# Deformable convolution, two expert layers and neighbourhood attention over image tokens

A Trainium2 kernel in raw Bass, and a series of changes to it. Each change is traced through the code, then its result is given.

The kernel handles 32 tiles of 128 pixels (four image rows each). `slots` gives the vector, scalar and tensor engines one shared order of parts, so that convolution, routing, experts, projections and attention of different tiles overlap. The pool engine gathers sampled patches for seven of the eight deformable groups into `got`, and the eighth is built from `tent` and `made` with matmuls. Attention forms its scores in PSUM banks `N[0]` and `N[1]`, normalises them in `prob`, turns them into `PT`, multiplies by the value windows in `vwin`, and collects per-head outputs in `OT` for the projection. `Steps` semaphores count named steps per turn and `Landed` semaphores count DMA completions; waits on them, and on plain semaphores such as `setup`, order the uses of shared buffers.

## The inputs

The reference program's inputs, by name, type and shape:

~~~text
x: float32 [4, 32, 32, 128]
L0_conv_v_w: float32 [128, 256]
L0_conv_v_b: float32 [256]
L0_conv_qd_w: float32 [128, 144]
L0_conv_qd_b: float32 [144]
L0_conv_qs_w: float32 [128, 72]
L0_conv_qw_w: float32 [128, 72]
L0_conv_qw_b: float32 [72]
L0_conv_out_w: float32 [256, 128]
L0_conv_out_b: float32 [128]
L0_conv_prior: float32 [1, 1, 1, 1, 9, 2]
L0_conv_dscale: float32 [1, 1, 1, 8, 1, 1]
L0_ffn_gate_w: float32 [128, 8]
L0_ffn_gate_b: float32 [8]
L0_ffn_w1: float32 [8, 128, 512]
L0_ffn_b1: float32 [8, 512]
L0_ffn_w2: float32 [8, 512, 128]
L0_ffn_b2: float32 [8, 128]
L1_conv_Wqkv: float32 [128, 384]
L1_conv_bqkv: float32 [384]
L1_conv_rpb: float32 [8, 13, 13]
L1_conv_Wproj: float32 [128, 128]
L1_conv_bproj: float32 [128]
L1_ffn_gate_w: float32 [128, 8]
L1_ffn_gate_b: float32 [8]
L1_ffn_w1: float32 [8, 128, 512]
L1_ffn_b1: float32 [8, 512]
L1_ffn_w2: float32 [8, 512, 128]
L1_ffn_b2: float32 [8, 128]
~~~

## The kernel

This version passes the check below. Parts that the changes do not touch are left out, as marked.

~~~python
from contextlib import ExitStack
import numpy as np
import concourse.bass as bass
from concourse import mybir
ALU = mybir.AluOpType
ACT = mybir.ActivationFunctionType
AX = mybir.AxisListType
F32 = mybir.dt.float32
I32 = mybir.dt.int32
U32 = mybir.dt.uint32
P = 128
B, H, W, D = 4, 32, 32, 128
TILE_ROWS = P // W
TB = H // TILE_ROWS
NT = B * TB
G, C, K = 8, 32, 9
GK = G * K
CORNERS = 4
DG = G - 1
NQ = DG
QJ = K
PATCH = CORNERS * C
PADM = W + 1
PATCHES = H * W + PADM
MAX_SCALE = 6.0
CORNER_AT = [0, 1, W, W + 1]
VW, OFFW = G * C, GK * 4
E, F = 8, 512
FC = F // P
CAPACITY = -(-5 * B * H * W // (4 * E))
BIGGEST = float(np.finfo(np.float32).max)
NH, HD, WIN = 8, 16, 7
BLK = 4
NB = W // BLK
KW = BLK + WIN - 1
KK = KW * KW
HALO = WIN // 2
PH = H + 2 * HALO
RING = 1
QRING = 4
LEAD = TB + 1
PLEAD = 2
SRING = 4
MADE = 3
PLACES = ("norm", "turn", "offsets", "places", "corners")
class Steps:
    def __init__(self, sem, names):
        self.sem, self.names, self.at = sem, names.split(), 0
    def begin(self, eng, begun=0):
        eng.sem_inc(self.sem, (2 + begun) * len(self.names))
    def step(self, name):
        assert self.names[self.at] == name, (self.names[self.at], name)
        self.at = (self.at + 1) % len(self.names)
        return self.sem, 1
    def done(self, name, turn):
        return self.sem, turn * len(self.names) + (2 * len(self.names) + self.names.index(name) + 1)
    def all(self, turn):
        return self.done(self.names[-1], turn)
class Landed:
    def __init__(self, sem, dmas=1, ahead=1):
        self.sem, self.dmas, self.ahead = sem, dmas, ahead
    def begin(self, eng, begun=0):
        eng.sem_inc(self.sem, 16 * self.dmas * (self.ahead + begun))
    def one(self):
        return self.sem, 16
    def through(self, turn):
        return self.sem, turn * (16 * self.dmas) + (1 + self.ahead) * 16 * self.dmas
def build(nc, x, v_w, v_b, qd_w, qd_b, qs_w, qw_w, qw_b, out_w, out_b, prior, dscale,
# ... lines 69 to 71 left out
    with ctx:
        def sb(name, shape, dt=F32):
            return ctx.enter_context(nc.sbuf_tensor(name, shape, dt))
        def sem(name):
            return ctx.enter_context(nc.semaphore(name))
        def bank(name):
            return ctx.enter_context(nc.psum_tensor(name, [P, 512], F32))
        patches = nc.dram_tensor("patches", (B * G * PATCHES, PATCH), F32, kind="Internal").ap()
        vpad = nc.dram_tensor("vpad", (B * PH, PH, D), F32, kind="Internal").ap()
        X = sb("X", [P, NT, D])
# ... lines 82 to 86 left out
        iota = sb("iota", [P, W])
        heads = sb("heads", [P, NH])
        dec = sb("dec", [P, E])
        wv = sb("wv", [D, VW])
# ... lines 91 to 105 left out
        bv = sb("bv", [P, D])
        wp = sb("wp", [P, NH, D])
        bias = sb("bias", [P, 3, 3, KK])
        rank = sb("rank", [P, SRING, GK], U32)
        wq = sb("wq", [P, SRING, GK * CORNERS])
        spot = sb("spot", [P, SRING, 3, K])
        st_p, mv_p = sb("st_p", [P, NT, 6]), sb("mv_p", [P, NT, 2])
        rs_p = sb("rs_p", [P, NT])
        got = sb("got", [P, NQ, QJ * PATCH])
        ranks = sb("ranks", [P, NQ, QJ], U32)
        tent = sb("tent", [P, 2, K, W])
        made = sb("made", [P, MADE, H * W])
# ... lines 118 to 123 left out
        xn_m = [sb(f"xn_m{n}", [P, D]) for n in range(2)]
        xt_m = [sb(f"xt_m{n}", [D, P]) for n in range(2)]
        route_b = [sb(f"route{n}", [P, 7, E]) for n in range(2)]
        small = [sb(f"small{n}", [P, 6]) for n in range(2)]
        gate_T = [sb(f"gate_T{n}", [E, P]) for n in range(2)]
        share = [sb(f"share{n}", [P, D]) for n in range(2)]
        hid = sb("hid", [P, 2, FC, P])
        acc = sb("acc", [P, D])
        fin = sb("fin", [P, 3, D])
        QT = sb("QT", [P, QRING, NB, BLK * BLK])
        KT = sb("KT", [P, RING * PH, PH])
        vt = sb("vt", [P, D])
        soft = sb("soft", [P, 4, NB])
        turns = sb("turns", [P, 1024])
        qbd = turns[:, :].rearrange("p (j h q) -> p j h q", j=NB, h=NH)
        spread = turns[:, :].rearrange("p (c q) -> p c q", c=TB)
        PT = sb("PT", [P, NB, P])[:, :, :]
        OT = sb("OT", [P, NH, P])[:, :, :]
        vwin = sb("vwin", [P, NB, D])[:, :, :]
        prob = sb("prob", [P, NB, KK])[:, :, :]
        arena = sb("arena", [P, 4 * D + VW + OFFW + 17 * GK])
        cut = [0]
        def part(n):
            cut[0] += n
            return arena[:, cut[0] - n:cut[0]]
        xn_p, xt_p = part(D), part(P)
        xn_o, xt_o = part(D), part(P)
        vsb, osb = part(VW), part(OFFW)
        sg = part(GK)
        pp, fl, fr, fr0, tmp = (part(2 * GK) for _ in range(5))
        wlin = part(4 * GK)
        wyw = part(2 * GK)
        pint = wyw.bitcast(I32)
        first_xn = got[:, 3, :].rearrange("p (t d) -> p t d", t=LEAD)
        first_xt = got[:, 4, :].rearrange("p (t d) -> p t d", t=LEAD)
        first_vs = got[:, 1:3, :].rearrange("p q f -> p (q f)").rearrange("p (t f) -> p t f", f=VW)
        zeros = got[:, 0, 0:PATCHES]
        Z = [bank("Z0"), bank("Z1")]
        Y = [bank("Y0"), bank("Y1")]
        M = bank("M")
        N = [bank("N0"), bank("N1")]
        CV = bank("CV")
        RB = [CV, M]
        ALL = [*Z, *Y, M, *N, CV]
# ... lines 168 to 179 left out
        y_out = Landed(sem("y_out"))
        got_q = [Landed(sem(f"got_{q}"), QJ, ahead=0) for q in range(NQ)]
        setup = sem("setup")
        val_v = Steps(sem("val_v"), "xn vals dense")
# ... lines 184 to 197 left out
        gath_g = Steps(sem("gath_g"), "c0 c1")
        conv_v = Steps(sem("conv_v"), " ".join(f"m{q} r{q}" for q in range(NQ)) + " add")
        conv_t = Steps(sem("conv_t"), "T proj")
        conv_s = Steps(sem("conv_s"), "T")
# ... lines 202 to 210 left out
        qkv_t = Steps(sem("qkv_t"), "xT qkv")
        att_v = Steps(sem("att_v"), "qbd s0 s1 max neg rsum norm o1 add")
        att_s = Steps(sem("att_s"), "exp p0 p1 o0")
        att_t = Steps(sem("att_t"), "s0 s1 p0 p1 o proj")
        passed = sem("passed")
        block = ctx.enter_context(nc.Block())
        def slots(eng, conv, route, experts, close, qkv, attend, values, places, dense):
            def slot(i, u1, u0, u0_before, ends, qk, att, e1, val=True, place=True, final=False):
# ... lines 219 to 221 left out
                def beside_second(e):
# ... lines 223 to 229 left out
                    if e == 1:
# ... lines 231 to 233 left out
                        if e1:
                            route("gate_T", 1, i - 4)
                        dense("make", i, range(0, 2))
                    if e == 2:
                        if qk:
# ... lines 239 to 241 left out
                        if e1:
                            route("share", 1, i - 4)
                        dense("sum", i, range(0, 2), i - 4 if att else None)
                        dense("make", i, range(2, 4))
                    if e == 3:
                        if ends:
                            route("turn", 0, i - 1, u0_before)
                        if qk:
                            qkv("norm", i - 2)
                        dense("sum", i, range(2, 4))
                        dense("make", i, range(4, 5))
                        if placed:
                            places("places", i - 1 + PLEAD)
                    if e == 4:
                        if ends:
                            route("logits", 0, i - 1, u0_before)
                        if qk:
                            qkv("turn", i - 2)
                        if placed:
                            places("corners", i - 1 + PLEAD)
                        if val:
                            values("norm", i + LEAD)
                        if place:
                            places("norm", i + PLEAD)
                        dense("sum", i, range(4, 5))
                        dense("make", i, range(5, 7))
                    if e == 5:
                        if ends:
                            route("gate", 0, i - 1)
                        if qk:
                            qkv("project", i - 2)
                        dense("sum", i, range(5, 7))
                        dense("make", i, range(7, 9))
                    if e == 6:
                        if ends:
                            route("gate_T", 0, i - 1)
                        conv(0, i)
                        dense("sum", i, range(7, 9))
                        dense("copy", i)
                    if e == 7:
                        if ends:
                            route("share", 0, i - 1)
                        conv(1, i)
                        dense("look", i)
# ... lines 286 to 466 left out
        CONSTS = PLACE_CONSTS = 0
        @block.sync
        def _(sp):
# ... lines 470 to 476 left out
            for dst, src in first:
                sp.dma_start(dst, src, allow_slow_non_contiguous=True).then_inc(first_in, 16)
            place_loads = [
                (ob[:, 0:2 * GK], qd_b.partition_broadcast(P)),
# ... lines 481 to 486 left out
            for dst, src in place_loads:
                sp.dma_start(dst, src, allow_slow_non_contiguous=True).then_inc(place_in, 16)
            PLACE_CONSTS = 16 * len(place_loads)
            sp.wait_ge(zeros_set, 1)
# ... lines 491 to 522 left out
            for dst, src in loads:
                sp.dma_start(dst, src, allow_slow_non_contiguous=True).then_inc(const_in, 16)
            CONSTS = 16 * len(loads)
            for qi in range(BLK):
# ... lines 527 to 554 left out
            windows = bass.AP(tensor=vpad.tensor, offset=0, ap=[
                [PH * D, B * PH], [D, KW], [BLK * D, NB], [1, D]])
            def load_window(t, stored):
                sp.wait_ge(*v_out.through(stored))
                sp.wait_ge(*att_t.done("o", t - 1))
                r = (t // TB) * PH + (t % TB) * TILE_ROWS
                for a in range(KW):
                    sp.dma_start(vwin[a * KW:(a + 1) * KW, :, :],
                                 windows[bass.ds(r + a, 1), :, :, :].rearrange("o c j d -> (o c) j d"))\
                        .then_inc(*v_in.one())
            yv = out.rearrange("b h w d -> (b h w) d")
            def store_out(t, u):
                sp.wait_ge(*exp_v.all(u))
                sp.dma_start(yv[bass.ds(t * P, P), :], X[:, bass.ds(t, 1), :].rearrange("p o d -> p (o d)"))\
                    .then_inc(*y_out.one())
            def slot(i, u1, qk, att, e1, val=True):
                if qk:
                    store_v(i - 2)
# ... lines 573 to 580 left out
            with sp.Fori(4, NT - LEAD) as i:
                slot(i, i * 2 - 5, True, True, True)
            with sp.Fori(NT - LEAD, NT) as i:
                slot(i, i * 2 - 5, True, True, True, val=False)
            u = 2 * NT - 5
            store_v(NT - 2)
            load_window(NT - 3, NT - 2)
            store_v(NT - 1)
            load_window(NT - 2, NT - 1)
            store_out(NT - 4, u + 1)
            load_window(NT - 1, NT - 1)
            for k in range(3):
                store_out(NT - 3 + k, u + 2 + k)
            sp.wait_ge(*y_out.through(NT - 1))
        @block.gpsimd
        def _(pool):
            gath_g.begin(pool)
            pool.memset(zeros, 0.0).then_inc(zeros_set, 1)
            pool.wait_ge(edges_out, 16 * 6)
            pool.wait_ge(first_out, 16 * CORNERS * LEAD)
            parts = (range(0, NQ - 1), range(NQ - 1, NQ))
            for b in range(B):
                if b > 0:
                    pool.wait_ge(*values_out.through(b * TB + TB - 1))
                table = patches[0:(b + 1) * G * PATCHES, :]
                with pool.Fori(b * TB, (b + 1) * TB) as t:
                    pool.wait_ge(*place_v.done("rank", t))
                    for k, groups in enumerate(parts):
                        if k == 1:
                            pool.wait_ge(*conv_v.done(f"r{NQ - 1}", t - 1))
                        j0, j1 = groups[0] * QJ, (groups[-1] + 1) * QJ
                        rt = rank[:, bass.ds(t % SRING, 1), j0:j1].rearrange("p o j -> p (o j)")
                        pool.tensor_copy(ranks[:, groups[0]:groups[-1] + 1, :].rearrange("p q j -> p (q j)"), rt)\
                            .then_inc(*gath_g.step(f"c{k}"))
                        pool.wait_ge(*gath_g.done(f"c{k}", t))
                        for q in groups:
                            pool.wait_ge(*conv_v.done(f"r{q}", t - 1))
                            pool.sem_inc(passed, 1)
                            for j in range(QJ):
# ... lines 620 to 622 left out
                                ).then_inc(*got_q[q].one())
                    for q in parts[0]:
                        pool.wait_ge(*got_q[q].through(t))
        @block.vector
        def _(v):
# ... lines 628 to 631 left out
            def values(part, t, before=None):
                d, s = val_v.done, val_v.step
                if part == "norm":
                    xt = X[:, bass.ds(t, 1), :].rearrange("p o d -> p (o d)")
                    v.wait_ge(*val_t.done("xT", t - 1))
                    v.tensor_scalar(xn_p, xt, mv_p[:, bass.ds(t, 1), 0:1].rearrange("p o a -> p (o a)"),
                                    rs_p[:, bass.ds(t, 1)], ALU.subtract, ALU.mult).then_inc(*s("xn"))
                if part == "values":
                    v.wait_ge(*val_t.done("vals", t))
                    v.wait_ge(*values_out.through(t - 1))
                    v.tensor_tensor(vsb, CV[:, P:P + VW],
                                    vb[:, :], ALU.add).then_inc(*s("vals"))
                    v.tensor_tensor(v_dense[:, bass.ds(t, 1), :].rearrange("p o f -> p (o f)"),
                                    CV[:, P + DG * C:P + VW], vb[:, DG * C:VW], ALU.add).then_inc(*s("dense"))
# ... lines 646 to 724 left out
            def dense(part, t, ks=(), before=None):
                d, s = dense_v.done, dense_v.step
                if part == "apart":
                    sp3 = spot[:, bass.ds(t % SRING, 1), 0:2, :].rearrange("p o a k -> p (o a) k")
                    v.wait_ge(*d("m8", t - 1))
                    v.tensor_tensor(tent[:, :, :, :].rearrange("p a k w -> p (a k) w"),
                                    iota[:, :].unsqueeze(1).to_broadcast([P, 2 * K, W]),
                                    sp3.rearrange("p a k -> p (a k)").unsqueeze(2).to_broadcast([P, 2 * K, W]),
                                    ALU.subtract).then_inc(*s("apart"))
                if part == "weigh":
                    v.wait_ge(*dense_s.done("tent", t))
                    wt = spot[:, bass.ds(t % SRING, 1), 2:3, :].rearrange("p o a k -> p (o a k)")
                    v.tensor_tensor(tent[:, 1, :, :], tent[:, 1, :, :],
                                    wt.unsqueeze(2).to_broadcast([P, K, W]), ALU.mult).then_inc(*s("weigh"))
                if part == "make":
                    for k in ks:
                        v.wait_ge(*(dense_t.done(f"k{k - MADE}", t) if k >= MADE else
                                    dense_t.done(f"k{k - MADE + K}", t - 1)))
                        if k == 0:
                            v.wait_ge(*d("weigh", t))
                        v.tensor_tensor(made[:, k % MADE, :].rearrange("p (y x) -> p y x", y=H),
                                        tent[:, 1, k, :].unsqueeze(2).to_broadcast([P, H, W]),
                                        tent[:, 0, k, :].unsqueeze(1).to_broadcast([P, H, W]), ALU.mult)\
                            .then_inc(*s(f"m{k}"))
# ... lines 749 to 794 left out
            for h in range(NH - 1, -1, -1):
                v.wait_ge(setup, 6 + (NH - 1 - h))
                v.tensor_scalar(wp[:, h, :], wp[:, 0, :], heads[:, h:h + 1], None, ALU.mult).then_inc(setup, 1)
            v.wait_ge(rpb_in, 16 * BLK * BLK)
            bt = bias[:, :, :, :].rearrange("p t j k -> p (t j) k")
            v.tensor_tensor(bt, bt, prob[:, 0:1, :].to_broadcast([P, 9, KK]), ALU.add).then_inc(setup, 1)
            v.wait_ge(setup, 7 + NH)
            def conv(part, t, placed=None):
                d, s = conv_v.done, conv_v.step
# ... lines 804 to 905 left out
            def qkv(part, t, u=None, before=None):
                d, s = qkv_v.done, qkv_v.step
                xt = X[:, bass.ds(t, 1), :].rearrange("p o d -> p (o d)")
                if part == "stats":
                    v.wait_ge(*exp_v.all(u))
                    v.sem_inc(passed, 1)
                    v.bn_stats(st_q[:, :], xt).then_inc(*s("stats"))
                    v.wait_ge(*d("stats", t))
                    v.sem_inc(passed, 1)
                    v.bn_aggr(mv_q[:, :], st_q[:, :]).then_inc(*s("aggr"))
                    v.wait_ge(*d("aggr", t))
                    v.tensor_scalar(sd_q[:, 0:1], mv_q[:, 1:2], 1e-6, None, ALU.add).then_inc(*s("eps"))
                if part == "norm":
                    v.wait_ge(*qkv_s.done("std", t))
                    v.reciprocal(rs_q[:, :], sd_q[:, 1:2]).then_inc(*s("rstd"))
                    v.wait_ge(*d("rstd", t))
                    v.tensor_scalar(xn_q[:, :], xt, mv_q[:, 0:1], rs_q[:, 0:1], ALU.subtract, ALU.mult)\
                        .then_inc(*s("xn"))
                if part == "project":
                    r = t % QRING
                    v.wait_ge(*qkv_t.done("qkv", t))
                    v.tensor_scalar(QT[:, bass.ds(r, 1), :, :].rearrange("p o j (a c) -> p (o a) j c", a=BLK),
                                    M[:, 128:256].rearrange("p (a j c) -> p a j c", a=BLK, j=NB),
                                    bq[:, 0:1], HD ** -0.5, ALU.add, ALU.mult).then_inc(*s("q"))
                    kr = (t // TB) % RING * PH + (t % TB) * TILE_ROWS + HALO
                    v.tensor_scalar(KT[:, bass.ds(kr, TILE_ROWS), HALO:HALO + W],
                                    M[:, 256:384].rearrange("p (a w) -> p a w", a=TILE_ROWS),
                                    bq[:, 1:2], None, ALU.add).then_inc(*s("k"))
                    v.wait_ge(*v_out.through(t - 1))
                    v.tensor_tensor(vt[:, :], M[:, 384:512], bv[:, :], ALU.add).then_inc(*s("v"))
            def attend(part, t, after=None, looked=None):
                d, s = att_v.done, att_v.step
                if part == "queries":
                    v.wait_ge(*att_t.done("s1", t - 1))
                    v.wait_ge(*dense_t.done("look", looked))
                    v.tensor_tensor(qbd, QT[:, bass.ds(t % QRING, 1), :, :].rearrange("p o j q -> p (o j) q")
                                    .unsqueeze(2).to_broadcast([P, NB, NH, BLK * BLK]),
                                    heads[:, :].unsqueeze(1).unsqueeze(3).to_broadcast([P, NB, NH, BLK * BLK]),
                                    ALU.mult).then_inc(*s("qbd"))
                if part == "scores":
                    row = (t % TB + (TB - 1)) // TB + (t % TB + 1) // TB
                    bt = bias[:, bass.ds(row, 1), :, :].rearrange("p o j k -> p (o j) k")
                    for k, blocks in enumerate((((0, 1, 0), (1, 4, 1)), ((4, 7, 1), (7, 8, 2)))):
                        v.wait_ge(*att_t.done(f"s{k}", t))
                        for j0, j1, kind in blocks:
                            a, b = (j0 % 4) * P, (j0 % 4 + j1 - j0) * P
                            ins = v.tensor_tensor(
                                prob[:, j0:j1, :],
                                N[k][:, a:b].rearrange("p (j k) -> p j k", k=P)[:, :, 0:KK],
                                bt[:, kind:kind + 1, :].to_broadcast([P, j1 - j0, KK]), ALU.add)
                        ins.then_inc(*s(f"s{k}"))
                    v.wait_ge(*d("s1", t))
                    v.tensor_reduce(soft[:, 0, :], prob, AX.X, ALU.max).then_inc(*s("max"))
                    v.wait_ge(*d("max", t))
                    v.tensor_scalar(soft[:, 1, :], soft[:, 0, :], -1.0, None, ALU.mult).then_inc(*s("neg"))
                if part == "weights":
                    v.wait_ge(*att_s.done("exp", t))
                    v.reciprocal(soft[:, 3, :], soft[:, 2, :]).then_inc(*s("rsum"))
                    v.wait_ge(*d("rsum", t))
                    v.tensor_tensor(prob, prob, soft[:, 3, :].unsqueeze(2).to_broadcast([P, NB, KK]), ALU.mult)\
                        .then_inc(*s("norm"))
                if part == "values":
                    v.wait_ge(*att_t.done("o", t))
                    v.tensor_copy(OT[:, 4:8, :].rearrange("p h n -> p (h n)"), N[1][:, :]).then_inc(*s("o1"))
                if part == "project":
                    xt = X[:, bass.ds(t, 1), :].rearrange("p o d -> p (o d)")
                    v.wait_ge(*att_t.done("proj", t))
                    v.tensor_tensor(xt, N[0][:, 0:D], xt, ALU.add).then_inc(*s("add"))
            slots(v, conv, route, experts, close, qkv, attend, values, places, dense)
        @block.scalar
        def _(a):
            for s in (first_s, place_s, dense_s, conv_s, *route_s, exp_s, qkv_s, att_s):
                s.begin(a)
            def values(part, t, before=None):
                if part == "turn":
                    a.wait_ge(*val_t.done("xT", t))
                    a.activation(xt_p, CV[:, 0:P], ACT.Copy).then_inc(*val_s.step("xT"))
            def places(part, t, before=None):
                s = place_s.step
                if part == "turn":
                    a.wait_ge(*place_t.done("xT", t))
                    a.activation(xt_o, CV[:, 384:512], ACT.Copy).then_inc(*s("xT"))
                if part == "offsets":
                    a.wait_ge(*place_v.done("offs", t))
                    a.activation(sg, osb[:, 2 * GK:3 * GK], ACT.Exp, scale=-1.0).then_inc(*s("exp"))
            def dense(part, t, ks=(), before=None):
                s = dense_s.step
                if part == "apart":
                    a.wait_ge(*dense_v.done("apart", t))
                    flat = tent[:, :, :, :].rearrange("p a k w -> p (a k w)")
                    a.activation(flat, flat, ACT.Abs).then_inc(*s("abs"))
                    a.wait_ge(*dense_s.done("abs", t))
                    a.activation(flat, flat, ACT.Relu, scale=-1.0, bias=1.0).then_inc(*s("tent"))
                if part == "copy":
                    for k in range(2):
                        a.wait_ge(*dense_t.done("k8", t))
                        a.wait_ge(*dense_t.done("look", t - 1))
                        a.activation(spread[:, 4 * k:4 * k + 4, :].rearrange("p c q -> p (c q)"), N[k][:, :],
                                     ACT.Copy).then_inc(*s(f"s{k}"))
                if part == "look":
                    a.wait_ge(*dense_t.done("look", t))
                    a.wait_ge(*conv_t.done("T", t - 1))
                    a.activation(summed[:, DG * C:VW], N[0][:, 0:C], ACT.Copy).then_inc(*s("out"))
            def measure(t0, t1, first):
                a.wait_ge(measured, first + 2 * (t1 - t0) + 1)
                a.activation(rs_p[:, t0:t1], rs_p[:, t0:t1], ACT.Sqrt).then_inc(measured, 1)
            measure(0, LEAD, 0)
            for t in range(LEAD):
                a.wait_ge(*first_t.done(f"xT{t}", 0))
                a.activation(first_xt[:, t, :], ALL[t % len(ALL)][:, 384:512], ACT.Copy)\
                    .then_inc(*first_s.step(f"xT{t}"))
            for part in PLACES:
# ... lines 1018 to 1022 left out
            def conv(part, t, placed=None):
                if part == "turn":
                    a.wait_ge(*conv_t.done("T", t))
                    a.activation(summed_T[:, :, :].rearrange("p n q -> p (n q)"), CV[:, 0:256], ACT.Copy)\
                        .then_inc(*conv_s.step("T"))
            def route(part, n, t, freed=None, after=None):
                s = route_s[n].step
                if part == "stats":
                    a.wait_ge(*route_v[n].done("eps", t))
                    a.activation(sd_m[:, 1:2], sd_m[:, 0:1], ACT.Sqrt).then_inc(*s("std"))
                if part == "turn":
                    a.wait_ge(*route_t[n].done("xT", t))
                    a.wait_ge(*exp_t.done("z7", freed))
                    a.activation(xt_m[n][:, :], RB[n][:, 0:P], ACT.Copy).then_inc(*s("xT"))
                if part == "logits":
                    a.wait_ge(*route_v[n].done("neg", t))
                    a.activation(route_b[n][:, 6, :], route_b[n][:, 0, :], ACT.Exp, bias=small[n][:, 1:2],
                                 accum_out=small[n][:, 3:4]).then_inc(*s("exp"))
                if part == "gate_T":
                    a.wait_ge(*route_t[n].done("gT", t))
                    a.activation(gate_T[n][:, :], RB[n][0:E, 152:280], ACT.Copy).then_inc(*s("gT"))
                if part == "share":
                    a.wait_ge(*route_t[n].done("b2", t))
                    a.activation(share[n][:, :], RB[n][:, 280:408], ACT.Copy).then_inc(*s("b2"))
            def experts(u, n, t, beside):
                def relu(e):
                    a.wait_ge(*exp_t.done(f"z{e}", u))
                    a.wait_ge(*(exp_t.done(f"y{e - 2}", u) if e >= 2 else exp_t.done(f"y{e + 6}", u - 1)))
                    for c in range(FC):
                        ins = a.activation(hid[:, e % 2, c, :], Z[e % 2][:, c * P:(c + 1) * P], ACT.Relu,
                                           bias=b1[n][:, e * FC + c:e * FC + c + 1])
                    ins.then_inc(*exp_s.step(f"h{e}"))
                relu(0)
                for e in range(E):
# ... lines 1057 to 1059 left out
            def close(u, n, t):
                pass
            def qkv(part, t, u=None, before=None):
                s = qkv_s.step
                if part == "stats":
                    a.wait_ge(*qkv_v.done("eps", t))
                    a.activation(sd_q[:, 1:2], sd_q[:, 0:1], ACT.Sqrt).then_inc(*s("std"))
                if part == "turn":
                    a.wait_ge(*qkv_t.done("xT", t))
                    a.activation(xt_q[:, :], M[:, 0:P], ACT.Copy).then_inc(*s("xT"))
            def attend(part, t, after=None, looked=None):
                s = att_s.step
                if part == "scores":
                    a.wait_ge(*att_v.done("neg", t))
                    for j in range(NB):
                        ins = a.activation(prob[:, j, :], prob[:, j, :], ACT.Exp, bias=soft[:, 1, j:j + 1],
                                           accum_out=soft[:, 2, j:j + 1])
                    ins.then_inc(*s("exp"))
                if part == "turn":
                    for k in range(2):
                        a.wait_ge(*att_t.done(f"p{k}", t))
                        a.activation(PT[0:KK, 4 * k:4 * k + 4, :].rearrange("p j q -> p (j q)"), N[k][0:KK, :],
                                     ACT.Copy).then_inc(*s(f"p{k}"))
                if part == "values":
                    a.wait_ge(*att_t.done("o", t))
                    a.activation(OT[:, 0:4, :].rearrange("p h n -> p (h n)"), N[0][:, :], ACT.Copy)\
                        .then_inc(*s("o0"))
            slots(a, conv, route, experts, close, qkv, attend, values, places, dense)
        @block.tensor
        def _(pe):
            for s in (first_t, place_t, dense_t, conv_t, *route_t, exp_t, qkv_t, att_t):
                s.begin(pe)
            def values(part, t, before=None):
                s = val_t.step
                if part == "turn":
                    pe.wait_ge(*val_v.done("xn", t))
                    pe.wait_ge(*val_v.done("dense", t - 1))
                    if before is not None:
                        pe.wait_ge(*route_s[0].done("b2", before))
                    pe.transpose(CV[:, 0:P], xn_p, ident[:, :]).then_inc(*s("xT"))
                if part == "values":
                    pe.wait_ge(*val_s.done("xT", t))
                    pe.matmul(CV[:, P:P + VW], xt_p, wv[:, :], start=True, stop=True).then_inc(*s("vals"))
            def places(part, t, before=None):
                s = place_t.step
                if part == "turn":
                    pe.wait_ge(*place_v.done("xn", t))
                    pe.wait_ge(*val_v.done("dense", before[0]))
                    pe.wait_ge(*place_v.done("offs", t - 1))
                    pe.wait_ge(*route_s[0].done("b2", before[1]))
                    pe.transpose(CV[:, 384:512], xn_o, ident[:, :]).then_inc(*s("xT"))
                if part == "offsets":
                    pe.wait_ge(*place_s.done("xT", t))
                    pe.matmul(CV[:, 0:OFFW], xt_o, wo[:, :], start=True, stop=True).then_inc(*s("offs"))
            def dense(part, t, ks=(), before=None):
                s = dense_t.step
                if part == "sum":
                    for k in ks:
                        pe.wait_ge(*dense_v.done(f"m{k}", t))
                        if k == 0:
                            pe.wait_ge(*dense_s.done("out", t - 1))
                            if before is not None:
                                pe.wait_ge(*att_v.done("add", before))
                        for c in range(TB):
                            ins = pe.matmul(N[c // 4][:, (c % 4) * P:(c % 4 + 1) * P],
                                            made[:, k % MADE, c * P:(c + 1) * P], ident[:, :],
                                            start=(k == 0 and c % 4 == 0), stop=(k == K - 1 and c % 4 == 3))
                        ins.then_inc(*s(f"k{k}"))
                if part == "look":
                    pe.wait_ge(*dense_s.done("s1", t))
                    for c in range(TB):
                        ins = pe.matmul(N[0][:, 0:C], spread[:, c, :],
                                        v_dense[:, bass.ds(t // TB * TB + c, 1), :].rearrange("p o c -> p (o c)"),
                                        start=(c == 0), stop=(c == TB - 1))
                    ins.then_inc(*s("look"))
            pe.wait_ge(first_in, 16 * 3)
            for t in range(LEAD):
# ... lines 1137 to 1141 left out
            for t in range(LEAD):
                pe.wait_ge(*first_s.done(f"xT{t + len(ALL) if t + len(ALL) < LEAD else t}", 0))
                if t >= len(ALL):
                    pe.wait_ge(*first_v.done(f"dense{t - len(ALL)}", 0))
                pe.matmul(ALL[t % len(ALL)][:, 0:VW], first_xt[:, t, :], wv[:, :], start=True, stop=True)\
                    .then_inc(*first_t.step(f"vals{t}"))
            pe.wait_ge(place_in, PLACE_CONSTS)
            pe.wait_ge(*first_v.all(0))
            for t in range(PLEAD):
                for part in PLACES:
                    places(part, t, (LEAD - 1, -1))
            pe.wait_ge(setup, 7 + NH)
            def conv(part, t, placed=None):
                s = conv_t.step
                if part == "turn":
                    pe.wait_ge(*conv_v.done(f"r{NQ - 1}", t))
                    pe.wait_ge(*dense_s.done("out", t))
                    pe.wait_ge(*route_s[0].done("b2", t - 1))
                    pe.wait_ge(*place_v.done("offs", placed))
                    for n in range(2):
                        ins = pe.transpose(CV[:, n * P:(n + 1) * P], summed[:, n * P:(n + 1) * P], ident[:, :])
                    ins.then_inc(*s("T"))
                if part == "project":
                    pe.wait_ge(*conv_s.done("T", t))
# ... lines 1166 to 1169 left out
            def route(part, n, t, freed=None, after=None):
                s = route_t[n].step
                if part == "turn":
                    pe.wait_ge(*route_v[n].done("xn", t))
                    if n == 1:
                        pe.wait_ge(*route_s[n].done("b2", t - 1))
                        pe.wait_ge(*qkv_v.done("v", after))
                    pe.transpose(RB[n][:, 0:P], xn_m[n][:, :], ident[:, :]).then_inc(*s("xT"))
                if part == "logits":
                    pe.wait_ge(*route_s[n].done("xT", t))
                    pe.matmul(RB[n][:, 128:136], xt_m[n][:, :], gw[n][:, :], start=True, stop=True)\
                        .then_inc(*s("lg"))
                if part == "gate":
                    pe.wait_ge(*route_v[n].done("hot", t))
                    hot = route_b[n][:, 2, :]
                    pe.matmul(RB[n][:, 136:144], tri[:, :], hot, start=True, stop=True)
                    pe.matmul(RB[n][:, 144:152], ones[:, :], hot, start=True, stop=True).then_inc(*s("cum"))
                if part == "gate_T":
                    pe.wait_ge(*route_v[n].done("gate", t))
                    pe.matmul(RB[n][0:E, 152:280], route_b[n][:, 5, :], ident[:, :], start=True, stop=True)\
                        .then_inc(*s("gT"))
                if part == "share":
                    pe.wait_ge(*route_s[n].done("gT", t))
                    pe.matmul(RB[n][:, 280:408], gate_T[n][:, :], b2[n][:, :], start=True, stop=True)\
                        .then_inc(*s("b2"))
            def experts(u, n, t, beside):
                s = exp_t.step
                def up(e):
# ... lines 1198 to 1200 left out
                    for c in range(FC):
                        ins = pe.matmul(Z[e % 2][:, c * P:(c + 1) * P], w1[n][:, e, c * P:(c + 1) * P],
                                        xt_m[n][:, :], start=True, stop=True)
                    ins.then_inc(*s(f"z{e}"))
                def down(e):
                    pe.wait_ge(*exp_s.done(f"h{e}", u))
                    if e % 4 == 0:
                        pe.wait_ge(*exp_v.done(f"a{e + 3}", u - 1))
                    for c in range(FC):
                        ins = pe.matmul(Y[e // 4][:, (e % 4) * D:(e % 4 + 1) * D], hid[:, e % 2, c, :],
                                        w2[n][:, e * FC + c, :], start=(c == 0), stop=(c == FC - 1))
                    ins.then_inc(*s(f"y{e}"))
                up(0)
                for e in range(E):
# ... lines 1215 to 1218 left out
            def close(u, n, t):
                pass
            def qkv(part, t, u=None, before=None):
                s = qkv_t.step
                if part == "turn":
                    pe.wait_ge(*qkv_v.done("xn", t))
                    pe.wait_ge(*route_s[1].done("b2", t - 2 if before is None else before))
                    pe.transpose(M[:, 0:P], xn_q[:, :], ident[:, :]).then_inc(*s("xT"))
                if part == "project":
                    pe.wait_ge(*qkv_s.done("xT", t))
                    for n in range(2):
                        pe.matmul(M[:, (n + 1) * P:(n + 2) * P], wqkv[:, n * D:(n + 1) * D], xt_q[:, :],
                                  start=True, stop=True)
                    pe.matmul(M[:, 384:512], xt_q[:, :], wqkv[:, 2 * D:3 * D], start=True, stop=True)\
                        .then_inc(*s("qkv"))
            def attend(part, t, after=None, looked=None):
                s = att_t.step
                if part == "queries":
# ... lines 1237 to 1239 left out
                    pe.wait_ge(*att_v.done("add", t - 1))
                    pe.wait_ge(*dense_s.done("out", looked))
                    for j in range(NB):
                        ins = pe.matmul(N[j // 4][:, (j % 4) * P:(j % 4) * P + KK],
                                        qbd[:, j, :, :].rearrange("p h q -> p (h q)"),
                                        KT[:, bass.ds(kr, KW), j * BLK:j * BLK + KW], start=True, stop=True)
                        if j % 4 == 3:
                            ins.then_inc(*s(f"s{j // 4}"))
                if part == "turn":
                    pe.wait_ge(*att_v.done("norm", t))
                    for j in range(NB):
                        ins = pe.transpose(N[j // 4][0:KK, (j % 4) * P:(j % 4 + 1) * P], prob[:, j, :],
                                           ident[:, :])
                        if j % 4 == 3:
                            ins.then_inc(*s(f"p{j // 4}"))
                if part == "values":
                    pe.wait_ge(*att_s.done("p1", t))
                    pe.wait_ge(*v_in.through(t))
                    for k in range(2):
                        for j in range(NB):
                            o = N[k][:, :].rearrange("p (h a w) -> p h a w", h=4, a=BLK)
                            ins = pe.matmul(o[:, :, :, j * BLK:(j + 1) * BLK], vwin[0:KK, j, :],
                                            PT[0:KK, j, k * 64:(k + 1) * 64], start=True, stop=True)
                    ins.then_inc(*s("o"))
                if part == "project":
                    pe.wait_ge(*att_v.done("o1", t))
                    pe.wait_ge(*att_s.done("o0", t))
                    pe.matmul(N[0][:, 0:D], ones[0:1, :], rows[:, 1, :], start=True, stop=False)
                    for h in range(NH):
                        ins = pe.matmul(N[0][:, 0:D], OT[:, h, :], wp[:, h, :], start=False, stop=(h == NH - 1))
                    ins.then_inc(*s("proj"))
            slots(pe, conv, route, experts, close, qkv, attend, values, places, dense)
def constants():
    p = np.arange(P)
    t = np.arange(NT)
    f = np.float32
    pos = np.zeros((P, NT, 2), f)
    pos[:, :, 0] = (p % W)[:, None]
    pos[:, :, 1] = (p // W)[:, None] + (t % TB)[None, :] * TILE_ROWS
    base = np.broadcast_to(np.arange(B * G).reshape(B, G) * PATCHES + PADM, (P, B, G)).astype(f)
    q = p % (BLK * BLK)
    a = np.arange(KW)
    ok = []
    for at, blocks in ((q // BLK, (0, 1, TB - 1)), (q % BLK, (0, 1, NB - 1))):
        first = np.array([4 * k for k in blocks])
        key = first[None, :, None] - HALO + a[None, None, :]
# ... lines 1286 to 1288 left out
    return {
        "c_ident": np.eye(P, dtype=f), "c_tri": np.triu(np.ones((P, P), f)), "c_pos": pos, "c_base": base,
        "c_iota": np.broadcast_to(np.arange(W), (P, W)).astype(f),
        "c_heads": (p[:, None] // HD == np.arange(NH)[None, :]).astype(f),
        "c_dec": np.broadcast_to(np.arange(E, 0, -1).astype(f), (P, E)).copy(),
        "c_mask": np.where(mask, f(0), f(-1e30)).astype(f).reshape(P, 3, 3, KK),
    }
CONV = ["v_w", "v_b", "qd_w", "qd_b", "qs_w", "qw_w", "qw_b", "out_w", "out_b", "prior", "dscale"]
MOE = ["gate_w", "gate_b", "w1", "b1", "w2", "b2"]
ATT = ["Wqkv", "bqkv", "rpb", "Wproj", "bproj"]
# ... lines 1299 to 1303 left out
def kernel(**inputs):
# ... lines 1305 to 1308 left out
    for name, a in {**{k: np.asarray(v) for k, v in inputs.items()}, **constants()}.items():
        a = np.ascontiguousarray(a)
        arrays[f"in_{name}"] = a
        aps[name] = nc.dram_tensor(f"in_{name}", a.shape, mybir.dt.from_np(a.dtype), kind="ExternalInput").ap()
    out = nc.dram_tensor("out_0", (B, H, W, D), F32, kind="ExternalOutput").ap()
# ... lines 1314 to 1317 left out
~~~

## The check

Each version is built for the chip and then run in the instruction-level simulator with its race detector on. The run must end, and the outputs must be finite and agree with the reference within bounds. A version can fail by a data race (a PSUM bank conflict among them), a semaphore race, a deadlock, NaN or inf, wrong values, a read of memory that it has not written, or a refusal by the build. The simulator fills memory that was never written with NaN and refuses most reads of bytes that still belong to an earlier tile.

## Change 1, to the kernel above

~~~diff
--- before.py
+++ after.py
@@ -139,6 +139,7 @@
         spread = turns[:, :].rearrange("p (c q) -> p c q", c=TB)
         PT = sb("PT", [P, NB, P])[:, :, :]
         OT = sb("OT", [P, NH, P])[:, :, :]
+        OT_of = OT.rearrange("p h (a k w) -> p (h a) k w", a=BLK, k=2)
         vwin = sb("vwin", [P, NB, D])[:, :, :]
         prob = sb("prob", [P, NB, KK])[:, :, :]
         arena = sb("arena", [P, 4 * D + VW + OFFW + 17 * GK])
@@ -257,14 +258,14 @@
                             route("logits", 0, i - 1, u0_before)
                         if qk:
                             qkv("turn", i - 2)
+                        dense("sum", i, range(4, 5))
+                        dense("make", i, range(5, 7))
                         if placed:
                             places("corners", i - 1 + PLEAD)
                         if val:
                             values("norm", i + LEAD)
                         if place:
                             places("norm", i + PLEAD)
-                        dense("sum", i, range(4, 5))
-                        dense("make", i, range(5, 7))
                     if e == 5:
                         if ends:
                             route("gate", 0, i - 1)
@@ -966,7 +967,7 @@
                         .then_inc(*s("norm"))
                 if part == "values":
                     v.wait_ge(*att_t.done("o", t))
-                    v.tensor_copy(OT[:, 4:8, :].rearrange("p h n -> p (h n)"), N[1][:, :]).then_inc(*s("o1"))
+                    v.tensor_copy(OT_of[:, :, 1, :], N[1][:, :].rearrange("p (g w) -> p g w", g=NH * BLK)).then_inc(*s("o1"))
                 if part == "project":
                     xt = X[:, bass.ds(t, 1), :].rearrange("p o d -> p (o d)")
                     v.wait_ge(*att_t.done("proj", t))
@@ -1082,7 +1083,7 @@
                                      ACT.Copy).then_inc(*s(f"p{k}"))
                 if part == "values":
                     a.wait_ge(*att_t.done("o", t))
-                    a.activation(OT[:, 0:4, :].rearrange("p h n -> p (h n)"), N[0][:, :], ACT.Copy)\
+                    a.activation(OT_of[:, :, 0, :], N[0][:, :].rearrange("p (g w) -> p g w", g=NH * BLK), ACT.Copy)\
                         .then_inc(*s("o0"))
             slots(a, conv, route, experts, close, qkv, attend, values, places, dense)
         @block.tensor
@@ -1255,11 +1256,10 @@
                 if part == "values":
                     pe.wait_ge(*att_s.done("p1", t))
                     pe.wait_ge(*v_in.through(t))
-                    for k in range(2):
-                        for j in range(NB):
-                            o = N[k][:, :].rearrange("p (h a w) -> p h a w", h=4, a=BLK)
-                            ins = pe.matmul(o[:, :, :, j * BLK:(j + 1) * BLK], vwin[0:KK, j, :],
-                                            PT[0:KK, j, k * 64:(k + 1) * 64], start=True, stop=True)
+                    for j in range(NB):
+                        o = N[j // 4][:, :].rearrange("p (h a w) -> p h a w", h=NH, a=BLK)
+                        ins = pe.matmul(o[:, :, :, (j % 4) * BLK:(j % 4 + 1) * BLK], vwin[0:KK, j, :],
+                                        PT[0:KK, j, :], start=True, stop=True)
                     ins.then_inc(*s("o"))
                 if part == "project":
                     pe.wait_ge(*att_v.done("o1", t))
~~~

The value matmuls now put column blocks 0–3 for every head in `N[0]` and blocks 4–7 in `N[1]`, the copies into `OT` go through `OT_of`, and a dense sum and make move earlier. Two things are to be checked: whether each `OT_of` half matches its bank's head, row and column order, and whether the waits still order every access around the moved `dense` calls.

`PT[0:KK, j, :]` has 128 query columns ordered as 8 heads, 4 rows, 4 columns. With `h=NH` and `a=BLK`, `w` is 16, so block `j` fills columns `64h + 16a + 4(j % 4) + c` of `N[j // 4]`, and four blocks fill 512. Each has `start=True`; the Trainium skill's PSUM page says that a group's first matmul clears a bank's written bits and not its data, so earlier blocks stand. `OT_of[:, :, k, :]` sends column `16g + w`, with `g = 4h + a`, to `128h + 32a + 16k + w`: head `h`, row `a`, image column `4j + c`. The halves are disjoint and fill all 1024 columns. Both copies wait for `o`, and the projection waits for `o1` and `o0`.

The tensor engine's `dense` acts on `"sum"`, and its `places` and `values` have no part named `"corners"` or `"norm"`, so its order stays. On the vector engine `m5` and `m6` come earlier. They wait for `k2` and `k3`, summed at `e == 3`, which were the last readers of `made` slots 2 and 0. Sum `k4` still waits for `m4`, also made at `e == 3`. Every access keeps its wait.

Verdict: it passes the check.

Result: the version passed the check.

## Change 2, on top of change 1

~~~diff
--- before.py
+++ after.py
@@ -258,14 +258,14 @@
                             route("logits", 0, i - 1, u0_before)
                         if qk:
                             qkv("turn", i - 2)
-                        dense("sum", i, range(4, 5))
-                        dense("make", i, range(5, 7))
                         if placed:
                             places("corners", i - 1 + PLEAD)
                         if val:
                             values("norm", i + LEAD)
                         if place:
                             places("norm", i + PLEAD)
+                        dense("sum", i, range(4, 5))
+                        dense("make", i, range(5, 7))
                     if e == 5:
                         if ends:
                             route("gate", 0, i - 1)
@@ -1083,7 +1083,7 @@
                                      ACT.Copy).then_inc(*s(f"p{k}"))
                 if part == "values":
                     a.wait_ge(*att_t.done("o", t))
-                    a.activation(OT_of[:, :, 0, :], N[0][:, :].rearrange("p (g w) -> p g w", g=NH * BLK), ACT.Copy)\
+                    a.activation(OT[:, 0:4, :].rearrange("p h n -> p (h n)"), N[0][:, :], ACT.Copy)\
                         .then_inc(*s("o0"))
             slots(a, conv, route, experts, close, qkv, attend, values, places, dense)
         @block.tensor
~~~

The dense sum and make return to their later place, and the scalar engine's copy of `N[0]` goes to `OT[:, 0:4, :]` instead of `OT_of[:, :, 0, :]`. Two things are to be checked: whether this copy and the vector engine's `OT_of[:, :, 1, :]` copy fill all of `OT` without overlap, and whether the column order of `N[0]` is that of `OT[:, 0:4, :]`.

The scalar copy writes `OT[:, 0:4, :]`, all 128 columns of heads 0–3. The vector copy writes `OT_of[:, :, 1, :]`: for all 8 heads, columns 16–31 of each 32-column row. For heads 4–7 that leaves columns 0–15, 32–47, 64–79 and 96–111 without a writer, 4 · 64 = 256 of 1024 columns. For heads 0–3 the two copies overlap on another 256 columns, and both wait only for `o`, so nothing orders them. That is a second fault, but whichever write lands last, the gap in heads 4–7 is the same.

`N[0]` holds column `64h + 16a + w` for all 8 heads, while `OT[:, 0:4, :]` reads the same offset as head `offset // 128`. Head 1's left half therefore lands in `OT[:, 0, 64:128]`, so even the written part is misplaced.

In the first turn `project` passes its waits on `o1` and `o0`. The matmuls with `OT[:, h, :]` for `h` 0 to 3 find every byte written; at `h = 4` the operand `OT[:, 4, :]` includes 64 columns never written, and the run stops on that read.

Verdict: it reads memory that it has not written, or goes out of bounds.

Result: the version read memory that it had not written, or went out of bounds.

~~~text
RuntimeError: Attempt to read data for sbuf tensor OT (id: 85) accessed memory that's partially uninitialized
~~~

## Change 3, to the kernel above

~~~diff
--- before.py
+++ after.py
@@ -139,6 +139,7 @@
         spread = turns[:, :].rearrange("p (c q) -> p c q", c=TB)
         PT = sb("PT", [P, NB, P])[:, :, :]
         OT = sb("OT", [P, NH, P])[:, :, :]
+        OT_of = OT.rearrange("p h (a k w) -> p (h a) k w", a=BLK, k=2)
         vwin = sb("vwin", [P, NB, D])[:, :, :]
         prob = sb("prob", [P, NB, KK])[:, :, :]
         arena = sb("arena", [P, 4 * D + VW + OFFW + 17 * GK])
@@ -598,7 +599,7 @@
             pool.memset(zeros, 0.0).then_inc(zeros_set, 1)
             pool.wait_ge(edges_out, 16 * 6)
             pool.wait_ge(first_out, 16 * CORNERS * LEAD)
-            parts = (range(0, NQ - 1), range(NQ - 1, NQ))
+            parts = (range(0, NQ - 2), range(NQ - 2, NQ))
             for b in range(B):
                 if b > 0:
                     pool.wait_ge(*values_out.through(b * TB + TB - 1))
@@ -966,7 +967,7 @@
                         .then_inc(*s("norm"))
                 if part == "values":
                     v.wait_ge(*att_t.done("o", t))
-                    v.tensor_copy(OT[:, 4:8, :].rearrange("p h n -> p (h n)"), N[1][:, :]).then_inc(*s("o1"))
+                    v.tensor_copy(OT_of[:, :, 1, :], N[1][:, :].rearrange("p (g w) -> p g w", g=NH * BLK)).then_inc(*s("o1"))
                 if part == "project":
                     xt = X[:, bass.ds(t, 1), :].rearrange("p o d -> p (o d)")
                     v.wait_ge(*att_t.done("proj", t))
@@ -1082,7 +1083,7 @@
                                      ACT.Copy).then_inc(*s(f"p{k}"))
                 if part == "values":
                     a.wait_ge(*att_t.done("o", t))
-                    a.activation(OT[:, 0:4, :].rearrange("p h n -> p (h n)"), N[0][:, :], ACT.Copy)\
+                    a.activation(OT_of[:, :, 0, :], N[0][:, :].rearrange("p (g w) -> p g w", g=NH * BLK), ACT.Copy)\
                         .then_inc(*s("o0"))
             slots(a, conv, route, experts, close, qkv, attend, values, places, dense)
         @block.tensor
~~~

The copies from `N[0]` and `N[1]` into `OT` go through the new view `OT_of`, and the gather's `parts` become groups 0–4 and 5–6. Two things are to be checked: whether group 5's gathers are done with `ranks` before the next `c1` copy overwrites it, and whether the unchanged value matmuls leave each bank in the head, row and column order of its `OT_of` half.

`c1` now copies `ranks[:, 5:7, :]`, and the closing loop waits for groups 0–4 only. Before `c1` the pool waits for `conv_v.done("r6", t - 1)`, count `15t + 29`, which includes `r5` at `15t + 27`. Step `r5` releases `got` slot 5 to the pool, so turn `t - 1`'s group 5 gathers have landed and been consumed, and their offsets are no longer read. This place holds.

The value matmuls still loop `for k in range(2)` with `h=4`, and `PT[0:KK, j, k * 64:(k + 1) * 64]` selects heads `4k` to `4k + 3`. Bank `N[k]` therefore holds column `128h' + 32a + w`, four heads with full 32-column rows. The copies read it as 32 groups of 16 and send group `g` to head `g // 4`, row `g % 4`, columns `16k` to `16k + 15`. Columns 16–31 of `N[0]`, head 0 row 0 right half, are `g = 1` and land in row 1's left half. Columns 0–15 of `N[1]`, head 4, land in `OT[:, 0, 16:32]`.

Only `g = 0` of `N[0]` and `g = 31` of `N[1]` stay in place, 32 of 1024 columns. Every column is written and finite, so `project` multiplies misplaced heads and pixels by `wp[:, h, :]` and the output values are wrong.

Verdict: it gives wrong values.

Result: the version gave wrong values.

~~~text
output 0 (4, 32, 32, 128): relative error 3.059e-01 (under 2e-2 is asked for); farthest at (1, 8, 23, 114): 3.156893491744995 for 1.256689190864563
~~~
